# A change to a kernel

A Trainium2 kernel in Tile for eight cores. Each change is traced through the code before it is run; then its result is given, and at the end why.

## The inputs

From the reference program:

~~~python
kernel_name = 'mk_cond_seq_d2_seqx_r4_7568c9'
~~~

The reference program's inputs, by name, type and shape, before any split over the cores:

~~~text
x: bfloat16 [128, 64, 256]
cond_1024: bfloat16 [128, 256]
L0_cond_mat_qkv_w: bfloat16 [768, 256]
L0_cond_q_bias: bfloat16 [256]
L0_cond_v_bias: bfloat16 [256]
L0_cond_scale_mul: bfloat16 [1, 16, 1, 1]
L0_cond_proj_w: bfloat16 [256, 256]
L0_cond_proj_b: bfloat16 [256]
L0_cond_ada_w: bfloat16 [1536, 256]
L0_cond_ada_b: bfloat16 [1536]
L0_cond_fc1_w: bfloat16 [1024, 256]
L0_cond_fc1_b: bfloat16 [1024]
L0_cond_fc2_w: bfloat16 [256, 1024]
L0_cond_fc2_b: bfloat16 [256]
L1_cond_norm_g: bfloat16 [256]
L1_cond_norm_b: bfloat16 [256]
L1_cond_Wq: bfloat16 [256, 256]
L1_cond_bq: bfloat16 [256]
L1_cond_Wk: bfloat16 [256, 256]
L1_cond_bk: bfloat16 [256]
L1_cond_Wv: bfloat16 [256, 256]
L1_cond_bv: bfloat16 [256]
L1_cond_emb_W: bfloat16 [256, 512]
L1_cond_emb_b: bfloat16 [512]
L1_cond_sn_g: bfloat16 [256]
L1_cond_sn_b: bfloat16 [256]
L1_cond_out_W: bfloat16 [256, 256]
L1_cond_out_b: bfloat16 [256]
~~~

## The kernel

This version passes the check below.

~~~python
import math
from contextlib import ExitStack, nullcontext
import concourse.bass as bass
import concourse.tile as tile
from concourse import mybir
from concourse.libnrt import PhysicalAddress, get_dma_mask_from_physical, logical_to_physical_core_id
BF = mybir.dt.bfloat16
F32 = mybir.dt.float32
AF = mybir.ActivationFunctionType
OP = mybir.AluOpType
AX = mybir.AxisListType
ET = mybir.EngineType
NT = 8
NCH = 4
LAG = 2
TPC = 2
CT = 256
def input_shard_spec():
    ax = ("core_a", "core_b", "hbm")
    return {"x": (ax, None, None), "cond_1024": (ax, None)}
def kernel(tc, ins, outs):
    nc = tc.nc
    out = outs[0]
    V, S, G, PE = nc.vector, nc.scalar, nc.gpsimd, nc.tensor
    groups = [list(range(8))]
    with ExitStack() as es:
        cst = es.enter_context(tc.tile_pool(name="cst", bufs=1))
        wk = es.enter_context(tc.tile_pool(name="wk", bufs=3))
        ps_a = es.enter_context(tc.tile_pool(name="ps_a", bufs=3, space=bass.MemoryType.PSUM))
        ps_y = es.enter_context(tc.tile_pool(name="ps_y", bufs=4, space=bass.MemoryType.PSUM))
        ps_b = es.enter_context(tc.tile_pool(name="ps_b", bufs=1, space=bass.MemoryType.PSUM))
        dr = es.enter_context(tc.tile_pool(name="dr", bufs=1, space=bass.MemoryType.DRAM))
        def C(shape, dt, name):
            return cst.tile(shape, dt, name=name)
        def W(shape, dt, name, tag=None, bufs=None):
            return wk.tile(shape, dt, name=name, tag=tag or name, **({"bufs": bufs} if bufs else {}))
        def PA(shape, dt, name):
            return ps_a.tile(shape, dt, name=name, tag="A")
        def PY(shape, dt, name):
            return ps_y.tile(shape, dt, name=name, tag="Y")
        def PB(shape, dt, name):
            return ps_b.tile(shape, dt, name=name, tag="B")
        S.preload_act_table_set("natural_log_exp_and_others")
        startup = tc.manual_schedule(engines={ET.PE, ET.DVE, ET.Activation, ET.Pool})
        startup.__enter__()
        ident = C([128, 128], BF, "ident")
        G.memset(ident[:], 0.0)
        G.affine_select(out=ident[:], in_=ident[:], compare_op=OP.not_equal, fill=1.0, base=0,
                        pattern=[[-1, 128]], channel_multiplier=1)
        nhalf = C([128, NT], F32, "nhalf")
        G.memset(nhalf[:], -0.5)
        ones = C([128, 256], BF, "ones")
        V.memset(ones[:], 0.0)
        V.memset(ones[0:1, :], 1.0)
        x_sb = C([128, NT, 256], BF, "x_sb")
        xv = ins["x"][:, :, :].rearrange("s l c -> (s l) c").rearrange("(t p) c -> p t c", p=128)
        cond_sb = C([16, 256], BF, "cond_sb")
        adaT = C([128, 2, 1536], BF, "adaT")
        qkvT = C([128, 2, 768], BF, "qkvT")
        projT = C([128, 2, 256], BF, "projT")
        fc1T = C([128, 2, 1024], BF, "fc1T")
        fc2T = C([128, 8, 256], BF, "fc2T")
        ada_w = ins["L0_cond_ada_w"]
        def row(name, n, eng):
            t = C([1, n], BF, "r_" + name)
            eng.dma_start(out=t[:], in_=ins[name][:].unsqueeze(0))
            return t
        nc.scalar.dma_start(out=cond_sb[:], in_=ins["cond_1024"][:, :])
        nc.sync.dma_start(out=x_sb[:, 0:2], in_=xv[:, 0:2])
        nc.sync.dma_start_transpose(out=adaT[:, :, 512:1280], in_=ada_w[512:1280, :])
        nc.sync.dma_start_transpose(out=qkvT[:], in_=ins["L0_cond_mat_qkv_w"][:, :])
        adab = row("L0_cond_ada_b", 1536, nc.scalar)
        qb = row("L0_cond_q_bias", 256, nc.scalar)
        smr = C([1, 16], BF, "smr")
        nc.scalar.dma_start(out=smr[:], in_=ins["L0_cond_scale_mul"][:, :, :, :].rearrange("a h b c -> a (h b c)"))
        nc.sync.dma_start(out=x_sb[:, 2:8], in_=xv[:, 2:8])
        nc.sync.dma_start_transpose(out=adaT[:, :, 0:512], in_=ada_w[0:512, :])
        vbias = row("L0_cond_v_bias", 256, nc.scalar)
        projb = row("L0_cond_proj_b", 256, nc.scalar)
        nc.sync.dma_start_transpose(out=projT[:], in_=ins["L0_cond_proj_w"][:, :])
        nc.sync.dma_start_transpose(out=adaT[:, :, 1280:1536], in_=ada_w[1280:1536, :])
        fc1b = row("L0_cond_fc1_b", 1024, nc.sync)
        W1 = C([128, 2, 768], BF, "W1")
        for i, n in enumerate(("L1_cond_Wq", "L1_cond_Wk", "L1_cond_Wv")):
            nc.sync.dma_start(out=W1[:, :, 256 * i:256 * i + 256], in_=ins[n][:, :].rearrange("(k p) o -> p k o", p=128))
        vb_col = C([4, 256], BF, "vb_col")
        for i, n in enumerate(("L1_cond_norm_g", "L1_cond_norm_b", "L1_cond_sn_g", "L1_cond_sn_b")):
            nc.sync.dma_start(out=vb_col[i:i + 1, :], in_=ins[n][:].unsqueeze(0))
        bq = row("L1_cond_bq", 256, nc.sync)
        bv = row("L1_cond_bv", 256, nc.sync)
        nc.sync.dma_start_transpose(out=fc1T[:], in_=ins["L0_cond_fc1_w"][:, :])
        nc.sync.dma_start_transpose(out=fc2T[:], in_=ins["L0_cond_fc2_w"][:, :])
        embW = C([128, 2, 512], BF, "embW")
        nc.sync.dma_start(out=embW[:], in_=ins["L1_cond_emb_W"][:, :].rearrange("(k p) o -> p k o", p=128))
        embb = row("L1_cond_emb_b", 512, nc.sync)
        outW = C([128, 2, 256], BF, "outW")
        nc.sync.dma_start(out=outW[:], in_=ins["L1_cond_out_W"][:, :].rearrange("(k p) o -> p k o", p=128))
        wz = C([128, 512], BF, "wz")
        V.memset(wz[:], 0.0)
        gblk = C([128, 8], BF, "gblk")
        V.tensor_reduce(out=gblk[:], in_=ident[:].rearrange("p (a b) -> p a b", b=16), axis=AX.X, op=OP.max)
        onehot = C([128, 4, 64], BF, "onehot")
        V.tensor_copy(onehot[:], ident[:, :4].unsqueeze(2).to_broadcast([128, 4, 64]))
        gsum = C([128, 32], BF, "gsum")
        G.memset(gsum[:], 0.0)
        G.tensor_copy(gsum[:, 0:8], gblk[:])
        e16 = C([1, 128], BF, "e16")
        G.memset(e16[:], 0.0)
        selg = C([128, 4, 8], BF, "selg")
        G.tensor_copy(selg[:], ident[:].rearrange("p (j a) -> p j a", a=32)[:, :, 0:8])
        expd = C([128, 4, 128], BF, "expd")
        G.tensor_copy(expd[:].rearrange("p j (a b) -> p j a b", b=16),
                      selg[:].unsqueeze(3).to_broadcast([128, 4, 8, 16]))
        def layer_norm(src, eps, act=False):
            st = W([128, TPC, 6], F32, "st")
            mv = W([128, TPC, 2], F32, "mv")
            for t in range(TPC):
                V.bn_stats(st[:, t], src[:, t])
            for t in range(TPC):
                V.bn_aggr(mv[:, t], st[:, t])
            rs = W([128, TPC], F32, "rs")
            ve = W([128, TPC], F32, "ve")
            V.tensor_scalar(ve[:], mv[:, :, 1], eps, None, OP.add)
            G.tensor_tensor(rs[:], ve[:], nhalf[:, :TPC], OP.pow)
            xh = W([128, TPC, 256], BF, "xh")
            if act:
                nb = W([128, TPC], F32, "nb")
                V.scalar_tensor_tensor(nb[:], mv[:, :, 0], -1.0, rs[:], OP.mult, OP.mult)
                for t in range(TPC):
                    S.activation(xh[:, t], src[:, t], AF.Identity, scale=rs[:, t:t + 1], bias=nb[:, t:t + 1])
                return xh
            for t in range(TPC):
                V.tensor_scalar(xh[:, t], src[:, t], mv[:, t, 0:1], rs[:, t:t + 1], OP.subtract, OP.mult)
            return xh
        w = PB([128, 512], F32, "warm")
        for _ in range(8):
            PE.matmul(w[:], lhsT=ident[:], rhs=wz[:], start=True, stop=True)
        ctp = PA([128, 2, 16], BF, "ctp")
        for k in range(2):
            PE.transpose(ctp[:, k], cond_sb[:, 128 * k:128 * k + 128], ident[:16, :16])
        ex = C([128, 32], F32, "ex")
        S.activation(ex[:], ctp[:].rearrange("p a b -> p (a b)"), AF.Exp, scale=-1.0)
        xh0 = layer_norm(x_sb[:, 0:2], 1e-6)
        V.tensor_scalar(ex[:], ex[:], 1.0, None, OP.add)
        V.reciprocal(ex[:], ex[:])
        scT = C([128, 2, 16], BF, "scT")
        V.tensor_tensor(scT[:].rearrange("p a b -> p (a b)"), ex[:], ctp[:].rearrange("p a b -> p (a b)"), OP.mult)
        smp = PB([128, 1], F32, "smp")
        for j in range(2):
            G.tensor_copy(e16[:, 32 * j:32 * j + 8], smr[:, 8 * j:8 * j + 8])
        PE.matmul(smp[:], lhsT=e16[:], rhs=ones[0:1, 0:1], start=True, stop=True)
        lsc = C([128, 1], F32, "lsc")
        V.tensor_scalar(lsc[:], smp[:], float(math.log(100.0)), 10.0 * math.log(2.0), OP.min, OP.add)
        def ada_pair(i):
            adp = PB([128, 4, 16], F32, "adp")
            for blk in range(4):
                col = (512, 1024)[blk // 2] + 256 * i + 128 * (blk % 2)
                for k in range(2):
                    PE.matmul(adp[:, blk], lhsT=adaT[:, k, col:col + 128], rhs=scT[:, k], start=(k == 0), stop=False)
                PE.matmul(adp[:, blk], lhsT=adab[:, col:col + 128], rhs=ones[0:1, :16], start=False, stop=True)
            sc = C([128, 2, 16], BF, f"sc{i}")
            V.tensor_scalar(sc[:], adp[:, 0:2], 1.0, None, OP.add)
            sh = C([128, 2, 16], BF, f"sh{i}")
            V.tensor_copy(sh[:], adp[:, 2:4])
            return sc, sh
        state0 = {}
        def dense(*specs):
            ts = [cst.tile([128, 2, 16, 64], BF, name=name, tag=tag) for _, name, tag in specs]
            for t, (_, name, _) in zip(ts, specs):
                P_[name] = t[:].rearrange("p k s l -> p k (s l)")
            def fill(c):
                for t, (src, _, _) in zip(ts, specs):
                    state0["dense"] = G.tensor_copy(t[:, :, 4 * c:4 * c + 4], src[:, :, 4 * c:4 * c + 4].unsqueeze(3).to_broadcast([128, 2, 4, 64]))
            return fill
        sc1, sh1 = ada_pair(0)
        P_ = {"sc1": sc1, "sh1": sh1}
        P_["f1"] = dense((sc1[:], "S1", "D0"), (sh1[:], "H1", "D2"))
        P_["f1"](0)
        def columns(rowt, n, name, dt=F32):
            p = PB([128, n], F32, "colp")
            for k in range(n):
                PE.matmul(p[:, k:k + 1], lhsT=rowt[:, 128 * k:128 * k + 128], rhs=ones[0:1, 0:1], start=True, stop=True)
            t = C([128, n], dt, name)
            state0["columns"] = V.tensor_copy(t[:], p[:])
            return t
        qbc = columns(qb, 2, "qbc")
        start_end = state0["columns"]
        pool_end = state0["dense"]
        startup.__exit__(None, None, None)
        brow = C([128, 5, 256], BF, "brow")
        V.memset(brow[:], 0.0)
        def gammas():
            gmp = PB([16, 512], F32, "gmp")
            for k in range(2):
                PE.matmul(gmp[:], lhsT=scT[:, k], rhs=adaT[:, k, 0:512], start=(k == 0), stop=False)
            PE.matmul(gmp[:], lhsT=ones[0:1, :16], rhs=adab[:, 0:512], start=False, stop=True)
            gms = C([16, 512], BF, "gms")
            S.activation(gms[:], gmp[:], AF.Copy)
            gmd = dr.tile([16, 512], BF, name="gmd")
            nc.sync.dma_start(out=gmd[:], in_=gms[:])
            Gam = C([128, NT, 512], BF, "Gam")
            gv = gmd[:].rearrange("(t two) c -> two t c", two=2)
            for h in range(2):
                nc.sync.dma_start(out=Gam[64 * h:64 * h + 64], in_=gv[h:h + 1].broadcast_to([64, NT, 512]))
            return Gam
        def transposed(xh):
            tp = PA([128, 2, 256], BF, "tp")
            for t in range(TPC):
                for k in range(2):
                    PE.transpose(tp[:, k, 128 * t:128 * t + 128], xh[:, t, 128 * k:128 * k + 128], ident[:])
            return tp
        def tok(c):
            return slice(CT * c, CT * c + CT)
        x1 = C([128, NT, 256], BF, "x1")
        x2 = C([128, NT, 256], BF, "x2")
        y_out = x1
        state = {"last_exp0": None, "last_gelu": None, "exps": 0, "gelus": 0}
        def after_gelu():
            return tc.issue_after(state["last_gelu"].ins) if state["last_gelu"] is not None else nullcontext()
        Vas = []
        for i in range(NCH):
            va = C([128, TPC, 16, 17], BF, f"va{i}")
            G.memset(va[:, :, :, 16:17], 1.0)
            Vas.append(va)
        def attn(c, safe):
            cs = slice(2 * c, 2 * c + 2)
            if c == 0 and not safe:
                xh = xh0
            else:
                with (nullcontext() if safe else tc.issue_after(start_end.ins)):
                    xh = layer_norm(x_sb[:, cs], 1e-6)
                    if c:
                        P_["f1"](c)
            yield
            tp = transposed(xh)
            xm = W([128, 2, CT], BF, "xm")
            V.tensor_tensor(xm[:], tp[:], P_["S1"][:, :, tok(c)], OP.mult)
            V.tensor_tensor(xm[:], xm[:], P_["H1"][:, :, tok(c)], OP.add)
            yield
            raw = W([128, 2, 2, CT], BF, "raw", bufs=3)
            sq = W([128, 2, 2, CT], BF, "sq", bufs=2)
            for i in range(2):
                p = PA([128, 2, CT], F32, "qkp")
                for m in range(2):
                    col = 256 * i + 128 * m
                    for k in range(2):
                        PE.matmul(p[:, m], lhsT=qkvT[:, k, col:col + 128], rhs=xm[:, k], start=(k == 0), stop=(k == 1))
                if i == 0:
                    for m in range(2):
                        S.activation(raw[:, i, m], p[:, m], AF.Identity, bias=qbc[:, m:m + 1])
                        S.activation(sq[:, i, m], p[:, m], AF.Square, bias=qbc[:, m:m + 1])
                else:
                    S.activation(raw[:, i], p[:], AF.Copy)
                    S.activation(sq[:, i], p[:], AF.Square)
            vp = PA([128, TPC, 256], F32, "vp")
            for t in range(TPC):
                for k in range(2):
                    PE.matmul(vp[:, t], lhsT=xm[:, k, 128 * t:128 * t + 128], rhs=qkvT[:, k, 512:768], start=(k == 0), stop=(k == 1))
            va = Vas[c]
            S.activation(va[:, :, :, 0:16], vp[:].rearrange("p t (h d) -> p t h d", d=16), AF.Copy)
            yield
            ssp = PB([128, CT], F32, "ssp")
            for j in range(4):
                PE.matmul(ssp[32 * j:32 * j + 32], lhsT=gsum[:], rhs=sq[:, j // 2, j % 2], start=True, stop=True, tile_position=(0, 32 * j))
            ssm = W([128, CT], F32, "ssm")
            V.tensor_scalar(ssm[:], ssp[:], 1e-24, None, OP.max)
            S.activation(ssm[:], ssm[:], AF.Ln, scale=float(2 ** 20))
            rT = W([128, CT], BF, "rT")
            S.activation(rT[:], ssm[:], AF.Exp, scale=-0.5, bias=lsc[:])
            yield
            nrm = W([128, 2, 2, CT], BF, "nrm", bufs=3)
            for i in range(2):
                rp = PA([128, 2, CT], F32, "rp")
                for m in range(2):
                    state["rp"] = PE.matmul(rp[:, m], lhsT=expd[:, 2 * i + m], rhs=rT[:], start=True, stop=True)
                nrm_i = V.tensor_tensor(nrm[:, i], raw[:, i], rp[:], OP.mult)
            odd = W([128, 2, 2, CT], BF, "odd", bufs=3)
            state["odd"] = nc.sync.dma_start(out=odd[0:112], in_=nrm[16:128])
            if not safe and c == 0:
                with tc.issue_after(state["rp"].ins), tc.issue_after(nrm_i.ins):
                    l1_params()
                    P_["Gam"] = gammas()
                    proj_bias()
                    ffn_params()
            srcs = (nrm, odd)
            yield
            nm4 = None
            if safe:
                mxr = W([128, TPC, 4, 32], BF, "mxr", bufs=1)
                V.memset(mxr[:], 0.0)
                mx = W([128, 4, TPC, 4], BF, "mx", bufs=1)
                spq = [PY([128, 512], F32, "spq") for _ in range(4)]
                for par in range(2):
                    for m in range(2):
                        for t in range(TPC):
                            for s in range(2):
                                for g in range(4):
                                    o = (t * 4 + m * 2 + par) * 64
                                    a, b = 32 * g, 32 * g + 16
                                    tk = slice(128 * t + 64 * s, 128 * t + 64 * s + 64)
                                    PE.matmul(spq[g][64 * s:64 * s + 64, o:o + 64], lhsT=srcs[par][a:b, 0, m, tk],
                                              rhs=srcs[par][a:b, 1, m, tk], start=True, stop=True, tile_position=(a, 64 * s))
                for g in range(4):
                    V.tensor_reduce(out=mx[:, g], in_=spq[g][:].rearrange("p (t j k) -> p t j k", t=2, k=64),
                                    axis=AX.X, op=OP.max)
                for rg in range(4):
                    for t in range(TPC):
                        V.tensor_copy(mxr[:, t, rg, 0:16].rearrange("p (g j) -> p g j", j=4), mx[:, :, t])
                mtp = PA([128, CT], BF, "mtp")
                for t in range(TPC):
                    PE.transpose(mtp[:, 128 * t:128 * t + 128], mxr[:, t].rearrange("p a b -> p (a b)"), ident[:])
                nm4 = W([128, CT], BF, "nm4", bufs=1)
                V.tensor_scalar(nm4[:], mtp[:], -1.0, None, OP.mult)
            P = W([128, 4, TPC, 4, 64], BF, "P", tag="big", bufs=3)
            sp = [PY([128, 512], F32, "sp") for _ in range(4)]
            for par in range(2):
                for m in range(2):
                    for t in range(TPC):
                        for s in range(2):
                            for g in range(4):
                                j = m * 2 + par
                                o = (t * 4 + j) * 64
                                a, b = 32 * g, 32 * g + 16
                                tk = slice(128 * t + 64 * s, 128 * t + 64 * s + 64)
                                state["sp"] = PE.matmul(sp[g][64 * s:64 * s + 64, o:o + 64], lhsT=srcs[par][a:b, 1, m, tk], rhs=srcs[par][a:b, 0, m, tk],
                                          start=True, stop=not safe, tile_position=(a, 64 * s))
                                if safe:
                                    PE.matmul(sp[g][64 * s:64 * s + 64, o:o + 64], lhsT=P_["sel"][a:b, 4 * g + j], rhs=nm4[a:b, tk],
                                              start=False, stop=True, tile_position=(a, 64 * s))
            for g in range(4):
                e = S.activation(P[:, g].rearrange("p t j q -> p (t j q)"), sp[g][:], AF.Exp)
            state["last_exp0"] = e
            state["exps"] += 1
            yield
            rec = W([128, TPC, 16], F32, "rec")
            on = W([128, TPC, 16, 16], BF, "on")
            for t in range(TPC):
                o_ = PY([128, 16, 17], F32, "op")
                for h in range(16):
                    m, g, par = h // 8, (h % 8) // 2, h % 2
                    for s in range(2):
                        PE.matmul(o_[64 * s:64 * s + 64, h], lhsT=P[64 * s:64 * s + 64, g, t, m * 2 + par], rhs=va[64 * s:64 * s + 64, t, h],
                                  start=True, stop=True, tile_position=(64 * s, 64 * s))
                V.reciprocal(rec[:, t], o_[:, :, 16])
                V.tensor_tensor(on[:, t], o_[:, :, 0:16], rec[:, t].unsqueeze(2).to_broadcast([128, 16, 16]), OP.mult)
            yield
            tp2 = transposed(on[:].rearrange("p t h d -> p t (h d)"))
            oT = W([128, 2, CT], BF, "oT")
            S.activation(oT[:], tp2[:], AF.Copy)
            yield
            pp = PA([128, TPC, 256], F32, "pp")
            for t in range(TPC):
                for k in range(2):
                    PE.matmul(pp[:, t], lhsT=oT[:, k, 128 * t:128 * t + 128], rhs=projT[:, k], start=(k == 0), stop=False)
                PE.matmul(pp[:, t], lhsT=ones[:, :128], rhs=brow[:, 0], start=False, stop=True)
            tt = W([128, TPC, 256], BF, "tt")
            V.tensor_tensor(tt[:], pp[:], P_["Gam"][:, cs, 0:256], OP.mult)
            V.tensor_tensor(x1[:, cs], tt[:], x_sb[:, cs], OP.add)
            yield
        def proj_bias():
            vbc = columns(vbias, 2, "vbc", BF)
            pbp = PB([1, 256], F32, "pbp")
            for k in range(2):
                PE.matmul(pbp[:], lhsT=vbc[:, k:k + 1], rhs=projT[:, k], start=(k == 0), stop=False)
            PE.matmul(pbp[:], lhsT=ones[0:1, 0:1], rhs=projb[:], start=False, stop=True)
            V.tensor_copy(brow[0:1, 0], pbp[:])
        def ffn_params():
            nc.sync.dma_start(out=brow[0:1, 1], in_=ins["L0_cond_fc2_b"][:].unsqueeze(0))
            nc.sync.dma_start(out=brow[0:1, 4], in_=ins["L1_cond_out_b"][:].unsqueeze(0))
            sc2, sh2 = ada_pair(1)
            P_["f2"] = dense((sc2[:], "S2", "D1"), (sh2[:], "H2", "D3"))
            P_.update(sc2=sc2, sh2=sh2, f1c=columns(fc1b, 8, "f1c"))
        def ffn(c):
            cs = slice(2 * c, 2 * c + 2)
            xh = layer_norm(x1[:, cs], 1e-6)
            P_["f2"](c)
            yield
            tp = transposed(xh)
            xm = W([128, 2, CT], BF, "xm")
            V.tensor_tensor(xm[:], tp[:], P_["S2"][:, :, tok(c)], OP.mult)
            V.tensor_tensor(xm[:], xm[:], P_["H2"][:, :, tok(c)], OP.add)
            yield "exps"
            hT = W([128, 8, CT], BF, "hT", tag="big", bufs=3)
            for q in range(4):
                hp = PY([128, 2, CT], F32, "hp")
                for fi in range(2):
                    f = 2 * q + fi
                    for k in range(2):
                        PE.matmul(hp[:, fi], lhsT=fc1T[:, k, 128 * f:128 * f + 128], rhs=xm[:, k], start=(k == 0), stop=(k == 1))
                with (tc.issue_after(state["last_exp0"].ins) if state["last_exp0"] is not None else nullcontext()):
                    for fi in range(2):
                        f = 2 * q + fi
                        state["last_gelu"] = S.activation(hT[:, f], hp[:, fi], AF.Gelu, bias=P_["f1c"][:, f:f + 1])
                if q % 2:
                    yield
            state["gelus"] += 1
            fp = PA([128, TPC, 256], F32, "fp")
            for t in range(TPC):
                for f in range(8):
                    PE.matmul(fp[:, t], lhsT=hT[:, f, 128 * t:128 * t + 128], rhs=fc2T[:, f], start=(f == 0), stop=False)
                PE.matmul(fp[:, t], lhsT=ones[:, :128], rhs=brow[:, 1], start=False, stop=True)
            tt = W([128, TPC, 256], BF, "tt")
            V.tensor_tensor(tt[:], fp[:], P_["Gam"][:, cs, 256:512], OP.mult)
            V.tensor_tensor(x2[:, cs], tt[:], x1[:, cs], OP.add)
            yield
        def l1_params():
            quiet = tc.issue_after(pool_end.ins)
            quiet.__enter__()
            Gt = C([128, NT, 256], BF, "Gt")
            cv = ins["cond_1024"][:, :].rearrange("(t two) c -> two t c", two=2)
            for h in range(2):
                nc.sync.dma_start(out=Gt[64 * h:64 * h + 64], in_=cv[h:h + 1].broadcast_to([64, NT, 256]))
            vcp = PB([128, 2, 4], BF, "vcp")
            for k in range(2):
                PE.transpose(vcp[:, k], vb_col[:, 128 * k:128 * k + 128], ident[:4, :4])
            vc = C([128, 2, 4], F32, "vc")
            V.tensor_copy(vc[:], vcp[:])
            nb_bf = C([128, 2], BF, "nb_bf")
            V.tensor_copy(nb_bf[:], vcp[:, :, 1])
            W1g = C([128, 2, 768], BF, "W1g")
            for k in range(2):
                G.tensor_tensor(W1g[:, k], W1[:, k], vc[:, k, 0:1].to_broadcast([128, 768]), OP.mult)
            hsum = C([128, 2, 16], F32, "hsum")
            wqv = W1g[:, :, 0:256].rearrange("p k (h d) -> p k h d", d=16)
            V.tensor_reduce(out=hsum[:], in_=wqv, axis=AX.X, op=OP.add)
            V.tensor_scalar(hsum[:], hsum[:], 1.0 / 16, None, OP.mult)
            for k in range(2):
                V.tensor_tensor(wqv[:, k], wqv[:, k], hsum[:, k].unsqueeze(2).to_broadcast([128, 16, 16]), OP.subtract)
            outWh = C([128, 2, 256], BF, "outWh")
            G.tensor_scalar(outWh[:], outW[:], 0.5, None, OP.mult)
            qbf = C([1, 256], F32, "qbf")
            for i, (col, br) in enumerate(((0, bq), (512, bv))):
                p = PB([1, 256], F32, "qvp")
                for k in range(2):
                    PE.matmul(p[:], lhsT=nb_bf[:, k:k + 1], rhs=W1[:, k, col:col + 256], start=(k == 0), stop=False)
                PE.matmul(p[:], lhsT=ones[0:1, 0:1], rhs=br[:], start=False, stop=True)
                if i == 0:
                    bsum = C([1, 16], F32, "bsum")
                    pv = p[:].rearrange("p (h d) -> p h d", d=16)
                    V.tensor_reduce(out=bsum[:], in_=pv, axis=AX.X, op=OP.add)
                    V.tensor_scalar(bsum[:], bsum[:], 1.0 / 16, None, OP.mult)
                    V.tensor_tensor(qbf[:].rearrange("p (h d) -> p h d", d=16), pv, bsum[:].unsqueeze(2).to_broadcast([1, 16, 16]), OP.subtract)
                    G.tensor_copy(brow[0:1, 2], qbf[:])
                else:
                    V.tensor_copy(brow[0:1, 3], p[:])
            emp = PB([128, 4, 16], F32, "emp")
            for blk in range(4):
                for k in range(2):
                    PE.matmul(emp[:, blk], lhsT=embW[:, k, 128 * blk:128 * blk + 128], rhs=scT[:, k], start=(k == 0), stop=False)
                PE.matmul(emp[:, blk], lhsT=embb[:, 128 * blk:128 * blk + 128], rhs=ones[0:1, :16], start=False, stop=True)
            em1 = C([128, 2, 16], F32, "em1")
            V.tensor_scalar(em1[:], emp[:, 0:2], 1.0, None, OP.add)
            Ac = C([128, 2, 16], BF, "Ac")
            Bc = C([128, 2, 16], BF, "Bc")
            for k in range(2):
                V.tensor_scalar(Ac[:, k], em1[:, k], vc[:, k, 2:3], None, OP.mult)
                V.scalar_tensor_tensor(Bc[:, k], em1[:, k], vc[:, k, 3:4], emp[:, 2 + k], OP.mult, OP.add)
            qc0 = columns(brow[0:1, 2], 2, "qc0")
            qshift = C([128, 2], F32, "qshift")
            G.tensor_scalar(qshift[:], qc0[:], -40.0, None, OP.add)
            noh = C([128, 4, 64], BF, "noh")
            G.tensor_scalar(noh[:], onehot[:, 0:4], -1.0, None, OP.mult)
            mkrs = []
            for i in range(3):
                t = C([128, 256], BF, f"mkr{i}")
                G.memset(t[:], 0.0)
                mkrs.append(t)
            nohv = noh[:].rearrange("p a b -> p (a b)")
            g2 = C([128, 2], BF, "g2")
            V.tensor_reduce(out=g2[:], in_=gblk[:].rearrange("p (g a) -> p a g", a=2), axis=AX.X, op=OP.max)
            v1s, ctxs = [], []
            for i in range(3):
                t = C([128, 2, 4, 34], BF, f"ctx{i}")
                G.tensor_copy(t[:, :, :, 32:34].rearrange("p s j a -> p (s j) a"), g2[:].unsqueeze(1).to_broadcast([128, 8, 2]))
                ctxs.append(t)
                t = C([128, TPC, 8, 33], BF, f"v1_{i}")
                G.memset(t[:, :, :, 32:33], 1.0)
                v1s.append(t)
            state["late"] = G.tensor_copy(W([128, 8], BF, "latet")[:], gblk[:])
            quiet.__exit__(None, None, None)
            P_.update(W1g=W1g, outWh=outWh, Gt=Gt, mkrs=mkrs, v1s=v1s, ctxs=ctxs, nohv=nohv, g2=g2, qshift=qshift, qc0=qc0, Ac=Ac, Bc=Bc, qbf=qbf)
        def safety_flag():
            onec = C([128, 1], BF, "onec")
            G.memset(onec[:], 1.0)
            wsq = W([128, 2, 256], BF, "wsq", tag="u")
            G.tensor_tensor(wsq[:], P_["W1g"][:, :, 0:256], P_["W1g"][:, :, 0:256], OP.mult)
            n2p = PB([1, 256], F32, "n2p")
            for k in range(2):
                PE.matmul(n2p[:], lhsT=onec[:], rhs=wsq[:, k], start=(k == 0), stop=(k == 1))
            bad = W([1, 256], F32, "bad", tag="th")
            V.tensor_scalar(bad[:], n2p[:], (110.0 / 16.0) ** 2, None, OP.is_gt)
            G.tensor_tensor(P_["qbf"][:], P_["qbf"][:], P_["qbf"][:], OP.mult)
            V.scalar_tensor_tensor(bad[:], P_["qbf"][:], 100.0, bad[:], OP.is_gt, OP.max)
            V.scalar_tensor_tensor(bad[:, 0:16], smr[:], math.log(80.0), bad[:, 0:16], OP.is_gt, OP.max)
            badr = C([1, 1], F32, "badr")
            V.tensor_reduce(out=badr[:], in_=bad[:], axis=AX.X, op=OP.max)
            flag = C([1, 1], mybir.dt.int32, "flag")
            V.tensor_copy(flag[:], badr[:])
            P_["flag"] = flag
        def open_collective():
            land = C([128, 7, NT, 256], BF, "land")
            land2 = dr.tile([128, 7, NT, 256], BF, name="land2")
            cc = es.enter_context(tc.collective(replica_groups=groups, shared_outs=[land[:], land2[:]], sems=NCH + 1))
            tc.add_manual_dep(cc.barrier_signals[0], state["late"].ins.name,
                              mybir.DependencyInfo(mybir.DependencyClass.NoSync, mybir.DependencyReason.DATA), reason="after the attention")
            P_.update(land=land, land2=land2, cc=cc)
        def layer1(c, safe):
            W1g, outWh, Gt, mkrs, v1s, ctxs, nohv, g2, qshift = (P_[k] for k in ("W1g", "outWh", "Gt", "mkrs", "v1s", "ctxs", "nohv", "g2", "qshift"))
            cs = slice(2 * c, 2 * c + 2)
            xh = layer_norm(x2[:, cs], 1e-5, True)
            if c == 0:
                P_["f3"] = dense((P_["Ac"][:], "Ad", "D0"), (P_["Bc"][:], "Bd", "D1"))
            yield
            tp = transposed(xh)
            xn = W([128, 2, CT], BF, "xn", tag="xm")
            S.activation(xn[:], tp[:], AF.Copy)
            yield
            ktp = PA([128, 2, CT], F32, "ktp")
            for m in range(2):
                for k in range(2):
                    PE.matmul(ktp[:, m], lhsT=W1g[:, k, 256 + 128 * m:384 + 128 * m], rhs=xn[:, k], start=(k == 0), stop=(k == 1))
            mk = W([128, 2, 4], BF, "mk")
            V.tensor_reduce(out=mk[:], in_=ktp[:].rearrange("p m (s l) -> p m s l", l=64), axis=AX.X, op=OP.max)
            mkp = PB([4, 256], BF, "mkp")
            for m in range(2):
                PE.transpose(mkp[:, 128 * m:128 * m + 128], mk[:, m], ident[:])
            mkr = mkrs[c % 3]
            V.tensor_copy(mkr[0:4], mkp[:])
            yield "gelus"
            kp = PA([128, TPC, 256], F32, "kp")
            for t in range(TPC):
                for k in range(2):
                    PE.matmul(kp[:, t], lhsT=xn[:, k, 128 * t:128 * t + 128], rhs=W1g[:, k, 256:512], start=(k == 0), stop=False)
                PE.matmul(kp[:, t], lhsT=nohv[:, 128 * t:128 * t + 128], rhs=mkr[:], start=False, stop=True)
            Ek = W([128, TPC, 256], BF, "Ek")
            with after_gelu():
                S.activation(Ek[:], kp[:], AF.Exp)
            vp = PA([128, TPC, 256], F32, "v1p")
            for t in range(TPC):
                for k in range(2):
                    PE.matmul(vp[:, t], lhsT=xn[:, k, 128 * t:128 * t + 128], rhs=W1g[:, k, 512:768], start=(k == 0), stop=False)
                PE.matmul(vp[:, t], lhsT=ones[:, :128], rhs=brow[:, 3], start=False, stop=True)
            v1 = v1s[c % 3]
            S.activation(v1[:, :, :, 0:32], vp[:].rearrange("p t (g d) -> p t g d", d=32), AF.Copy)
            yield
            nmq = None
            if safe:
                qn = PA([128, TPC, 256], F32, "qn")
                for t in range(TPC):
                    for k in range(2):
                        PE.matmul(qn[:, t], lhsT=xn[:, k, 128 * t:128 * t + 128], rhs=W1g[:, k, 0:256], start=(k == 0), stop=False)
                    PE.matmul(qn[:, t], lhsT=ones[:, :128], rhs=brow[:, 2], start=False, stop=True)
                mq = W([128, TPC, 16], BF, "mq", bufs=1)
                V.tensor_reduce(out=mq[:], in_=qn[:].rearrange("p t (h d) -> p t h d", d=16), axis=AX.X, op=OP.max)
                mqp = PA([16, CT], BF, "mqp")
                for t in range(TPC):
                    PE.transpose(mqp[:, 128 * t:128 * t + 128], mq[:, t], ident[:])
                nmq = W([16, CT], BF, "nmq", bufs=1)
                V.tensor_scalar(nmq[:], mqp[:], -1.0, None, OP.mult)
            qp = PA([128, 2, CT], F32, "q1p")
            for m in range(2):
                for k in range(2):
                    PE.matmul(qp[:, m], lhsT=W1g[:, k, 128 * m:128 * m + 128], rhs=xn[:, k], start=(k == 0), stop=(k == 1 and not safe))
                if safe:
                    PE.matmul(qp[:, m], lhsT=P_["exph"][:, m], rhs=nmq[:], start=False, stop=True)
            Eq = W([128, 2, CT], BF, "Eq", tag="oT")
            with after_gelu():
                for m in range(2):
                    S.activation(Eq[:, m], qp[:, m], AF.Exp, bias=(P_["qc0"] if safe else qshift)[:, m:m + 1])
            yield
            cp = [PY([128, 4, 64], F32, "cp") for _ in range(2)]
            for t in range(TPC):
                for m in range(2):
                    for s in range(2):
                        for g in range(4):
                            PE.matmul(cp[s][32 * g:32 * g + 32, 2 * t + m, 0:33],
                                      lhsT=Ek[64 * s:64 * s + 64, t, 128 * m + 32 * g:128 * m + 32 * g + 32],
                                      rhs=v1[64 * s:64 * s + 64, t, 4 * m + g], start=True, stop=True, tile_position=(64 * s, 32 * g))
            rd = W([128, 2, 4], F32, "rd")
            mr = W([128, 8, 2], BF, "mr")
            for s in range(2):
                V.reciprocal(rd[:, s], cp[s][:, :, 32])
            V.tensor_tensor(mr[:], g2[:].unsqueeze(1).to_broadcast([128, 8, 2]),
                            rd[:].rearrange("p s j -> p (s j)").unsqueeze(2).to_broadcast([128, 8, 2]), OP.mult)
            ctx = ctxs[c % 3]
            for s in range(2):
                V.tensor_tensor(ctx[:, s, :, 0:32].rearrange("p j (a l) -> p j a l", l=16),
                                cp[s][:, :, 0:32].rearrange("p j (a l) -> p j a l", l=16),
                                mr[:, 4 * s:4 * s + 4].unsqueeze(3).to_broadcast([128, 4, 2, 16]), OP.mult)
            yield
            yn = W([128, TPC, 2, 4, 32], BF, "yn", tag="on")
            rq = W([128, 4, 4, 2], F32, "rq")
            yp = [PY([128, 4, 64], F32, "yp") for _ in range(4)]
            for t in range(TPC):
                for m in range(2):
                    for s in range(2):
                        for g in range(4):
                            PE.matmul(yp[g][64 * s:64 * s + 64, 2 * t + m, 0:34],
                                      lhsT=Eq[32 * g:32 * g + 32, m, 128 * t + 64 * s:128 * t + 64 * s + 64],
                                      rhs=ctx[32 * g:32 * g + 32, s, 2 * t + m], start=True, stop=True, tile_position=(32 * g, 64 * s))
            for g in range(4):
                V.reciprocal(rq[:, g], yp[g][:, :, 32:34])
                V.tensor_tensor(yn[:, :, :, g].rearrange("p t m (a l) -> p (t m) a l", l=16),
                                yp[g][:, :, 0:32].rearrange("p j (a l) -> p j a l", l=16),
                                rq[:, g].unsqueeze(3).to_broadcast([128, 4, 2, 16]), OP.mult)
            yield
            P_["f3"](c)
            yh = layer_norm(yn[:].rearrange("p t m g l -> p t (m g l)"), 1e-5, True)
            yield
            tp3 = transposed(yh)
            hm = W([128, 2, CT], BF, "hm")
            V.tensor_tensor(hm[:], tp3[:], P_["Ad"][:, :, tok(c)], OP.mult)
            G.tensor_tensor(hm[:], hm[:], P_["Bd"][:, :, tok(c)], OP.add)
            th = W([128, 2, CT], BF, "th")
            with after_gelu():
                S.activation(th[:], hm[:], AF.Tanh, scale=0.5)
            yield
            u = W([128, 2, CT], BF, "u")
            V.tensor_tensor(u[:], hm[:], th[:], OP.mult)
            yield
            fp = PA([128, TPC, 256], F32, "fop")
            for t in range(TPC):
                ts_ = slice(128 * t, 128 * t + 128)
                for k in range(2):
                    PE.matmul(fp[:, t], lhsT=hm[:, k, ts_], rhs=outWh[:, k], start=(k == 0), stop=False)
                for k in range(2):
                    PE.matmul(fp[:, t], lhsT=u[:, k, ts_], rhs=outWh[:, k], start=False, stop=False)
                PE.matmul(fp[:, t], lhsT=ones[:, :128], rhs=brow[:, 4], start=False, stop=True)
            tt = W([128, TPC, 256], BF, "tt")
            V.tensor_tensor(tt[:], fp[:], Gt[:, cs], OP.mult)
            (G if c < NCH - 1 else V).tensor_tensor(y_out[:, cs], tt[:], x2[:, cs], OP.add)
        entered = []
        def ship(cs, dst_tile, sem):
            cc = P_["cc"]
            for arm in tc.SwitchCoreId([ET.Pool], n=128):
                r = arm.logical % 8
                if r == 0:
                    if not entered:
                        cc.wait_entry_barrier(synchronizes=[])
                    continue
                dst = logical_to_physical_core_id(arm.logical - r, arm.node_id_4)
                pa = PhysicalAddress.from_phys(dst, node_id=arm.node_id_4)
                cc.remote_dma(dst_tile[:, r - 1, cs], y_out[:, cs], remote_sem=sem, pid=pa.pnc, routing_id=pa.rid,
                              dma_engine_mask=get_dma_mask_from_physical(arm.pa.phys, dst))
            entered.append(1)
        ov = out[:, :, :].rearrange("s l c -> (s l) c").rearrange("(r t p) c -> p r t c", r=8, p=128)
        def store(cs, src_tile, sem):
            cc = P_["cc"]
            for arm in tc.SwitchCoreId([ET.Pool, ET.SP], n=128):
                if arm.logical % 8 == 0:
                    nsend = sum(bin(get_dma_mask_from_physical(logical_to_physical_core_id(arm.logical + r, arm.node_id_4), arm.pa.phys)).count("1") for r in range(1, 8))
                    cc.wait_inc(sem, nsend, acquire=[src_tile[:, :, cs]])
                    nc.sync.dma_start(out=ov[:, 0, cs], in_=y_out[:, cs])
                    for r in range(7):
                        nc.sync.dma_start(out=ov[:, r + 1, cs], in_=src_tile[:, r, cs])
        def cslice(c):
            return slice(2 * c, 2 * c + 2)
        def chunk(c, safe, deliver):
            yield from attn(c, safe)
            yield from ffn(c)
            if not safe and c == NCH - 1:
                safety_flag()
            yield from layer1(c, safe)
            if deliver:
                if c == 0:
                    open_collective()
                cc = P_["cc"]
                ship(cslice(c), P_["land"], cc.sems[c])
                yield
                if c:
                    store(cslice(c - 1), P_["land"], cc.sems[c - 1])
        def wavefront(gens, lag):
            n = len(gens)
            prog, need, done = [0] * n, [None] * n, [False] * n
            while not all(done):
                for c in range(n):
                    if done[c] or (c and not done[c - 1] and prog[c - 1] - prog[c] < lag):
                        continue
                    if need[c] is not None and state[need[c]] < n:
                        continue
                    try:
                        need[c] = next(gens[c])
                        prog[c] += 1
                    except StopIteration:
                        done[c] = True
        wavefront([chunk(c, False, True) for c in range(NCH)], LAG)
        land, land2, cc, flag, sc1, sc2, sh1 = (P_[k] for k in ("land", "land2", "cc", "flag", "sc1", "sc2", "sh1"))
        store(cslice(NCH - 1), land, cc.sems[NCH - 1])
        unsafe = nc.values_load(flag[0:1, 0:1], min_val=0, max_val=1)
        state.update(last_exp0=None, last_gelu=None, exps=0, gelus=0)
        with tc.If(unsafe != 0):
            sel = W([128, 16, 64], BF, "sel", tag="sq", bufs=2)
            selr = C([128, 32], F32, "selr")
            V.tensor_reduce(out=selr[:], in_=ident[:].rearrange("p (g r) -> p r g", r=32), axis=AX.X, op=OP.max)
            V.tensor_copy(sel[:], selr[:, 0:16].unsqueeze(2).to_broadcast([128, 16, 64]))
            P_["sel"] = sel
            exph = W([16, 2, 128], BF, "exph", tag="hm")
            V.tensor_copy(exph[:].rearrange("p m (a b) -> p m a b", b=16),
                          ident[0:16, 0:16].rearrange("p (m a) -> p m a", a=8).unsqueeze(3).to_broadcast([16, 2, 8, 16]))
            eh = C([16, 2, 128], BF, "eh")
            V.tensor_copy(eh[:], exph[:])
            P_["exph"] = eh
            P_["f1"] = dense((sc1[:], "S1", "D0"), (sh1[:], "H1", "D2"))
            P_["f1"](0)
            P_["f2"] = dense((sc2[:], "S2", "D1"), (P_["sh2"][:], "H2", "D3"))
            for step in (lambda c: attn(c, True), ffn):
                for c in range(NCH):
                    for _ in step(c):
                        pass
            for c in range(NCH):
                for _ in layer1(c, True):
                    pass
            ship(slice(0, NT), land2, cc.sems[NCH])
            store(slice(0, NT), land2, cc.sems[NCH])
~~~

## The check

Each version is built for the chip and then run in the instruction-level simulator with its race detector on. The run must end, and the outputs must be finite and agree with the reference within bounds. A version can fail by a data race, a semaphore race, a deadlock, NaN or inf, wrong values, a read of memory that it has not written, or a refusal by the build. The simulator fills memory that was never written with NaN and refuses most reads of bytes that still belong to an earlier tile. Tile gives a tile its slot at its first write; tiles of one tag take their slots in the order in which the code first writes them, while other ready work may be reordered; a deadlock over slots is found when the kernel is built.

## Change 1, to the kernel above

~~~diff
--- before.py
+++ after.py
@@ -12,7 +12,7 @@
 ET = mybir.EngineType
 NT = 8
 NCH = 4
-LAG = 2
+LAG = 3
 TPC = 2
 CT = 256
 def input_shard_spec():
@@ -672,12 +672,15 @@
         def wavefront(gens, lag):
             n = len(gens)
             prog, need, done = [0] * n, [None] * n, [False] * n
+            moved = True
             while not all(done):
+                free, moved = not moved, False
                 for c in range(n):
-                    if done[c] or (c and not done[c - 1] and prog[c - 1] - prog[c] < lag):
+                    if done[c] or (c and not free and not done[c - 1] and prog[c - 1] - prog[c] < lag):
                         continue
                     if need[c] is not None and state[need[c]] < n:
                         continue
+                    moved = True
                     try:
                         need[c] = next(gens[c])
                         prog[c] += 1
~~~

### Trace

1. Hunks.
 - Hunk 1: `LAG = 2` becomes 3. It reaches only `wavefront`, so it alters the order in which the four chunks are emitted, and through that every rotating tag in `wk`, `ps_a`, `ps_y`, `ps_b`, plus the hand-rotated `mkrs`, `v1s`, `ctxs`.
 - Hunk 2: `moved`/`free`; a round in which nothing moved lets the next round ignore the lag, but not `need`.

2. Step numbers. `attn` yields 9 times: LN 1, xm 2, raw/sq 3, rT 4, nrm/odd 5, P 6, on 7, oT 8, x1 9. `ffn` gives 10 (LN), 11 ("exps"), 12, 13, 14. `layer1` gives 15 (LN), 16 (xn), 17 ("gelus"), 18 (Ek), 19 (Eq), 20 (ctx), 21 (yn), 22 (yh), 23 (th), 24 (u); step 25 ships. `exps` rises in step 6, `gelus` in step 14.

3. Does the host loop end? Progress rises to 3,1,0,0, then 5,3,1,0 and so on, to 11,9,7,5. Chunk 0 needs `exps`=4, but chunk 3 has not done step 6 and every difference is 2. With lag 3 alone this spins for ever. The idle round sets `free`: 11,10,8,6, and `exps` is 4. Then 12,10,8,6; 13,11,9,7; up to 17,15,13,11. Free: 17,16,14,12. Idle, free: 17,17,15,13. Idle, free: chunk 1 now waits on "gelus", giving 17,17,16,14, and `gelus` is 4. Chunk 0 runs on; the states 20,18,16,14 and 21,19,17,15 follow, until all are done. The loop ends.

4. Can slots deadlock? If every allocation in emission order finds a slot whose readers were all emitted earlier, all slot edges point backward and no cycle can form. So live tiles per tag need counting.
 - PSUM: `tp`, `qkp`, `vp`, `sp`, `op`, `hp`, `fp`, `cp`, `yp`, `ssp`, `mkp` are each consumed in the step that writes them. No bank is held across a yield, so the interleaving cannot matter.

5. Tag `xm` (3 slots) is the tightest. Attention tiles live steps 2–3, `ffn` tiles F 11–13, `xn` tiles X 16–19. At 16,14,12,10, X0 joins F2. At 17,15,13,11, F2 is read out before F3 is written: X0, F3. First free round: X1 makes X0, F3, X1, three. Second: chunk 3 reaches 13, so F3 ends. Third: X2 makes X0, X1, X2, exactly three. X3 comes at 22,20,18,16, after X0 and X1 passed step 19. It never reaches four.

6. Tag `big` (3): P lives 6–7, hT 12–14. P3 is written in the first free round. hT0 joins only P3; at 14,12,10,8 hT0 is read before hT1 starts. hT3 (chunk 3 at 12) follows hT2's read in chunk 2's step 14 of the same round. Closed.

7. Others: `sq` (2 slots) lives 3–4, `raw` 3–5, `nrm`/`odd` 5–6, `oT` 8–9 and `Eq` 19–21, `Ek` 18–20, `hm` 23–25. Differences of two steps leave at most two live. `wsq` and `bad` are consumed in chunk 3's step 15, before chunk 0 writes `th` or `u`.

8. Does a free round break hand rotation? `mkrs[c % 3]`: chunk 3 writes `mkrs[0]` in step 17, with chunk 0 already at 23, past its read in step 18. `v1s[0]` and `ctxs[0]` are likewise read at steps 20 and 21, before chunk 3's steps 18 and 20. No later value replaces one still to be read in emission order.

9. Are names set before use? `P_["Gam"]`, `P_["f2"]` and the layer-1 weights come in chunk 0's step 5, ahead of any step 9 or 10. `f3` is created in chunk 0's step 15 and first filled in its step 22, after chunk 3's step 11 read S2 from D1 and its step 2 read S1 from D0. Its `Ad`/`Bd` slices are filled per chunk before step 23.

10. `issue_after` edges: Gelu waits on `last_exp0`, which is chunk 3's exp since "exps" still blocks in a free round. Layer-1 exps follow chunk 3's last Gelu. Both edges point backward.

11. Collective order: ship 0, ship 1, store 0, ship 2, store 1, ship 3, store 2, store 3. Each chunk keeps its own `cc.sems[c]`, and `entered` is set by ship 0. Senders wait on no store of core 0. Nothing new shares a semaphore.

12. Weighing: no fault was met. The riskiest new access is X2 into tag `xm` in the third free round, with X0 and X1 live; the preceding round's step 13 of chunk 3 closes it by ending F3. Arithmetic per chunk is unchanged. The forecast is a pass, the remaining doubt lying in scheduler behaviour not visible here.

Verdict before the run: it passes the check (chance of passing: 90 in 100).

### Result

The version passed the check.

## Why change 1 passed

A near version deadlocked:

~~~text
concourse.bass_interp.DeadlockException: Deadlock detected!
Tile op_954 (needed by I-955, InstMatmult from kernel.py::342) is waiting for a slot of tag 'Y' of pool 'ps_y' (bufs=4); all of that tag's slots are held by sp_880, sp_881, sp_882, sp_883.
Tile P_879 (needed by I-948, InstActivation from kernel.py::331) is waiting for a slot of tag 'big' of pool 'wk' (bufs=3); all of that tag's slots are held by P_660, P_733, P_806.
Tile Bd_1620 (needed by I-2203, InstTensorCopy from kernel.py::173) is waiting for a slot of tag 'D1' of pool 'cst' (bufs=1); all of that tag's slots are held by S2_614.
[cut]
~~~

From that version to this one:

~~~diff
--- before.py
+++ after.py
@@ -13,5 +13,5 @@
 NT = 8
 NCH = 4
-LAG = 1
+LAG = 3
 TPC = 2
 CT = 256
~~~

The deciding tag is `big`, allocated by `P = W([128, 4, TPC, 4, 64], BF, "P", tag="big", bufs=3)`: three slots for four chunks. Each `P` is written in step 6 and read by the `op` matmuls in step 7.

The near version has `LAG = 1`. Once a chunk steps, `prog[c - 1] - prog[c] < lag` is already false for the next, so all four move in lockstep and step 6 emits four `P` tiles before any step 7. The message then closes a cycle:
- `P_879` waits for `P_660`, `P_733` and `P_806`.
- The first readers of `P_660` write `op_954`, which waits for tag `Y`; the readers of the other two write later tiles of that tag.
- `Y` is held by `sp_880` to `sp_883`, whose exps write `P_879`.

That `sp_880` to `sp_883` belong to the fourth chunk is inferred from the code. `Bd_1620` is likely downstream.

With `LAG = 3`, neighbours stay two steps apart around step 6. Each chunk does step 7 before the next does step 6, so one `P` at a time is pending in emission order. The stall at 11,9,7,5 is broken by `free`, and chunk 2 has done step 7 before that stall, while chunk 3 writes `P` only in the free round after it. The deciding rule is the stated one: one tag's tiles take slots in code order.

On a chip. No chip run of this version is shown, and a pass in the simulator leaves that open.

The trace in hindsight. The forecast was right. Step 6 decided it, with step 3 showing that emission ends. The recounted states agree: 11,9,7,5, then 11,10,8,6, then 17,15,13,11, 17,16,14,12, 17,17,15,13, 17,17,16,14 and 20,18,16,14. The ship and store order of step 11 also recounts.

Step 4 is right that PSUM's own slot edges point backward in any order, but too wide in "so the interleaving cannot matter": in the near run the interleaving left all four `Y` slots with `sp` tiles, because their exps waited for `big`. The truth is that PSUM is safe only while the SBUF tags taken by its readers are, which steps 5 to 7 supply for the tags they count, step 6 for `big`.

The result settles the doubt over scheduler behaviour for this build.

To carry over. When a change alters how generators over shared rotating tags are interleaved, list the emission order and count each tag's tiles written before the oldest is read, including tags that PSUM evacuations must write. Check too that the host loop gets past its lag and count gates.
